# A change to a kernel

A Trainium2 kernel in raw Bass. Each change is traced through the code before it is run; then its result is given, and at the end why.

## The inputs

The reference program's inputs, by name, type and shape:

~~~text
x: float32 [10000, 768]
src: int32 [20000]
dst: int32 [20000]
L0_gnn_W0: float32 [768, 768]
L0_gnn_al0: float32 [12, 64]
L0_gnn_ar0: float32 [12, 64]
L0_gnn_b0: float32 [768]
L0_gnn_W1: float32 [768, 768]
L0_gnn_al1: float32 [12, 64]
L0_gnn_ar1: float32 [12, 64]
L0_gnn_b1: float32 [768]
L0_gnn_W2: float32 [768, 768]
L0_gnn_al2: float32 [1, 768]
L0_gnn_ar2: float32 [1, 768]
L0_gnn_b2: float32 [768]
L1_gnn_W1: float32 [1024, 768]
L1_gnn_att_src1: float32 [8, 128]
L1_gnn_att_dst1: float32 [8, 128]
L1_gnn_b1: float32 [1024]
L1_gnn_W2: float32 [768, 1024]
L1_gnn_att_src2: float32 [1, 768]
L1_gnn_att_dst2: float32 [1, 768]
L1_gnn_b2: float32 [768]
~~~

## The kernel

This version passes the check below. Parts that the changes do not touch are left out, as marked.

~~~python
from contextlib import ExitStack
import concourse.bass as bass
from concourse import mybir
ALU = mybir.AluOpType
ACT = mybir.ActivationFunctionType
F32 = mybir.dt.float32
I32 = mybir.dt.int32
AX = mybir.AxisListType.X
P = 128
NODES = 10000
TILES = (NODES + P - 1) // P
ROWS = TILES * P
EDGES = 20000
EC = (EDGES + P - 1) // P
EPAD = EC * P
D = 768
DW = 1024
SLOPE = 0.2
LN_EPS = 1e-5
FAR = 1 << 20
NONE = -2e30
FLOOR = -1e30
RSQRT_BITS = 0x5F3759DF
BUCKETS = 8
RING = 4
START, LEN, SELF, NODE, SRC = 0, 1, 2, 3, 4
ROW = 8
STEPS = TILES
FURTHER, TRIPLE, SEVERAL, SEVERAL_OF = (2 * TILES + k for k in (1, 2, 3, 4))
ZMAX = 1044
class Layer:
    def __init__(self, din, heads, dim, eps, residual):
        self.din, self.heads, self.dim = din, heads, dim
        self.out = heads * dim
        self.kc = din // P
        self.groups = 2 if self.out == D else 3
        self.width = -(-(self.out + 2 * heads) // (2 * self.groups)) * 2 * self.groups
        self.cols = self.width // self.groups
        self.eps, self.residual = eps, residual
LAYERS = [Layer(D, 12, 64, 1e-30, True), Layer(D, 12, 64, 1e-30, True), Layer(D, 1, 768, 1e-30, True),
          Layer(D, 8, 128, 1e-16, False), Layer(DW, 1, 768, 1e-16, False)]
AFTER = ["elu", "elu", "norm_x", "relu", "norm_y"]
class Tile:
    def __init__(self, t, par, use):
        self.t, self.par, self.use = t, par, use
    def ahead(self):
        return Tile(self.t + 1, 1 - self.par, self.use + self.par)
    def back(self, n):
        if n == 0:
            return self
        if (self.par + n) % 2 == self.par:
            return Tile(self.t - n, self.par, self.use - n // 2)
        if self.par == 1:
            return Tile(self.t - n, 0, self.use - (n - 1) // 2)
        return Tile(self.t - n, 1, self.use - (n + 1) // 2)
def tile_loop(eng, body, peel, tail=0):
    for t in range(peel):
        body(Tile(t, t % 2, t // 2))
    pairs = (TILES - peel - tail) // 2
    with eng.Fori(0, pairs) as i:
        for k in range(2):
            par = (peel + k) % 2
            body(Tile(i * 2 + (peel + k), par, i + (peel + k) // 2))
    for t in range(peel + 2 * pairs, TILES):
        body(Tile(t, t % 2, t // 2))
LAST = Tile(TILES - 1, (TILES - 1) % 2, (TILES - 1) // 2)
USES = [(TILES + 1) // 2, TILES // 2]
def gat_program(nc, x_tiles, x_rows, dst_ext, src_ext, edge_no, node_rows, ident_in, before_in,
                weights, lefts, rights, biases, turned_biases, out):
    with ExitStack() as ctx:
        def sb(name, shape, dt=F32):
            return ctx.enter_context(nc.sbuf_tensor(name, shape, dt))
        def sem(name):
            return ctx.enter_context(nc.semaphore(name))
        z_dram = [nc.dram_tensor(f"z{a}_rows", (ROWS, L.width), F32).ap() for a, L in enumerate(LAYERS)]
        y_dram = nc.dram_tensor("y_rows", (ROWS, D), F32).ap()
        node_tab = nc.dram_tensor("node_tab", (ROWS, ROW), I32).ap()
        place_tab = nc.dram_tensor("place_tab", (ROWS, ROW), I32).ap()
        w_sb = [sb(f"w{a}", [P, L.kc, L.width]) for a, L in enumerate(LAYERS)]
        near = sb("near", [P, 2, 4, ZMAX])
        acc = sb("acc", [P, 2, DW])
        expo = sb("expo", [P, DW])
        h = sb("h", [P, 2, DW])
        hT = sb("hT", [P, 2, DW])
        zout = sb("zout", [P, 2, ZMAX])
        bias = sb("bias", [P, D])
        bias_t = sb("bias_t", [P, 3, DW // P])
        resid = sb("resid", [P, 2, D])
        ident = sb("ident", [P, P])
        before = sb("before", [P, P])
# ... lines 91 to 93 left out
        dst_i = more_i[:, 0:3 * EC].rearrange("p (k c) -> p k c", k=3)
        src_i = sb("src_i", [P, 3, EC], I32)
        edge_i = sb("edge_i", [P, EC], I32)
        scans = sb("scans", [P, 5, EC])
        erow = more_i[:, 3 * EC:(ROW + 4) * EC].rearrange("p (c k) -> p c k", k=ROW + 1)
        lasts = sb("lasts", [P, 5])
        carried = sb("carried", [P, 4, P + 1])
        carry = sb("carry", [P, 4])
        counts = sb("counts", [P, 6, BUCKETS])
        rank_f = sb("rank_f", [P, TILES])
        rank_i = sb("rank_i", [P, 2, TILES], I32)
        stage = sb("stage", [P, RING, ROW + 1], I32)
        idx_tab = sb("idx_tab", [P, TILES, 4], I32)
# ... lines 107 to 132 left out
        xw_s = sb("xw_s", [P, 4, 12])
        xslot = sb("xslot", [P, 2])
        xmask = sb("xmask", [P, 2])
        stats = sb("stats", [P, 2, 6])
        mean_var = sb("mean_var", [P, 2, 2])
        rstd = sb("rstd", [P, 2, 4], I32)
        leftright = [near[:, 0, 0:2], near[:, 0, 2:4], near[:, 1, 0:2], h, resid]
        onehot = near[:, 1, 2, 0:BUCKETS * TILES]
        running = near[:, 1, 3, 0:BUCKETS * TILES]
        zeros = acc[:, 0, 0:EC]
        across = acc[:, 0, 2 * P:7 * P]
        most = scans[:, 0:2, :].rearrange("p q c -> p (q c)")
        erow_flat = erow[:].rearrange("p c k -> p (c k)")
        nload = erow_flat[:, 0:TILES * ROW].rearrange("p (c k) -> p c k", k=ROW)
        nrow = erow_flat[:, TILES * ROW:TILES * (2 * ROW + 1)].rearrange("p (c k) -> p c k", k=ROW + 1)
        one_row = expo[:, 0:BUCKETS * TILES]
        keep = expo[:, BUCKETS * TILES:BUCKETS * TILES + EC]
        etmp = acc[:, 1, 0:EC]
        wprod = acc[:, 0, :]
        zps = ctx.enter_context(nc.psum_tensor("zps", [P, 2, 3, 512], F32))
        tps = ctx.enter_context(nc.psum_tensor("tps", [P, 1024], F32))
# ... lines 154 to 165 left out
        wchain = sem("wchain")
# ... lines 167 to 173 left out
        w_ready = sem("w_ready")
# ... lines 175 to 192 left out
        gathered = [sem(f"gathered{i}") for i in range(2)]
        rows_used = sem("rows_used")
        dif_ready = sem("dif_ready")
        exp_ready = sem("exp_ready")
        xdif_ready = sem("xdif_ready")
        xexp_ready = sem("xexp_ready")
        gathered_more = [sem(f"gathered_more{i}") for i in range(2)]
        elu_biased = sem("elu_biased")
        extra_in = sem("extra_in")
        extra_used = sem("extra_used")
        src_in = sem("src_in")
        acc_ready = sem("acc_ready")
        elu_ready = sem("elu_ready")
        summed = sem("summed")
        h_ready = sem("h_ready")
        normed_ready = sem("normed_ready")
        turned = sem("turned")
        hT_ready = sem("hT_ready")
        mm_done = sem("mm_done")
        z_ready = sem("z_ready")
# ... lines 213 to 215 left out
        def alone(eng):
            eng.sem_inc(waits_met, 1)
        def heads_of(ap, L):
            return ap.rearrange("p (h d) -> p h d", h=L.heads)
        def over_dim(ap, L):
            return ap.unsqueeze(2).to_broadcast([P, L.heads, L.dim])
        @block.sync
        def _(sp):
            for k in range(3):
                sp.dma_start(dst_i[:, k, :], dst_ext[k:k + EPAD].rearrange("(p c) -> p c", c=EC)).then_inc(edges_in, 16)
                sp.dma_start(src_i[:, k, :], src_ext[k:k + EPAD].rearrange("(p c) -> p c", c=EC)).then_inc(edges_in, 16)
            sp.dma_start(edge_i[:], edge_no).then_inc(edges_in, 16)
            sp.dma_start(ident[:], ident_in).then_inc(consts_in, 16)
            sp.dma_start(before[:], before_in).then_inc(consts_in, 16)
            sp.dma_start(node_tab, node_rows).then_inc(rows_in, 16)
            def load_weights(a):
                L = LAYERS[a]
                sp.dma_start(w_sb[a][:, :, 0:L.out], weights[a].rearrange("(c p) n -> p c n", p=P)).then_inc(w_in[a], 16)
                sp.dma_start(leftright[a][:, 0, 0:L.out], lefts[a].to_broadcast([P, L.out])).then_inc(w_in[a], 16)
                sp.dma_start(leftright[a][:, 1, 0:L.out], rights[a].to_broadcast([P, L.out])).then_inc(w_in[a], 16)
            for k, a in enumerate(a for a in range(5) if not AFTER[a].startswith("norm")):
                sp.dma_start(bias_t[:, k, 0:LAYERS[a].out // P], turned_biases[k]).then_inc(bias_t_in, 16)
            def load_bias(a):
                L = LAYERS[a]
                sp.dma_start(bias[:], biases[a].to_broadcast([P, L.out])).then_inc(bias_in, 16)
            load_weights(0)
            for a in range(1, 5):
                load_weights(a)
            load_bias(2)
            def store_z0(T):
                sp.wait_ge(z_ready, T.t + 1)
                sp.dma_start(z_dram[0].rearrange("(t p) n -> t p n", p=P)[bass.ds(T.t, 1)].rearrange("t p n -> (t p) n"),
                             zout[:, T.par, 0:LAYERS[0].width]).then_inc(z0_out[T.par], 16)
            def move(T):
                if not (isinstance(T.t, int) and T.t < 2):
                    sp.wait_ge(mm_done, T.t - 1)
                sp.dma_start(hT[:, T.par, 0:D], x_tiles[bass.ds(T.t, 1)].rearrange("t p n -> (t p) n")).then_inc(x_in[T.par], 16)
                if not (isinstance(T.t, int) and T.t < 2):
                    store_z0(T.back(2))
            tile_loop(sp, move, 3)
            store_z0(LAST.back(1))
            store_z0(LAST)
            sp.wait_ge(rows_used, TILES * 3)
            load_bias(4)
        @block.tensor
        def _(pe):
            def products(a, T):
                L = LAYERS[a]
                for g in range(L.groups):
                    for c in range(L.kc):
                        mm = pe.matmul(zps[:, T.par, g, 0:L.cols], hT[:, T.par, c * P:(c + 1) * P],
                                       w_sb[a][:, c, g * L.cols:(g + 1) * L.cols],
                                       start=(c == 0), stop=(c == L.kc - 1))
                mm.then_inc(mm_done, 1)
            def first_layer(T):
                pe.wait_ge(x_in[T.par], (T.use + 1) * 16)
                if not (isinstance(T.t, int) and T.t < 2):
                    pe.wait_ge(z_ready, T.t - 1)
                products(0, T)
            pe.wait_ge(consts_in, 32)
            pe.wait_ge(lasts_ready, 1)
# ... lines 277 to 282 left out
            turn.then_inc(carry_turned, 1)
            pe.wait_ge(w_ready, 1)
            part = 43
            first_layer(Tile(0, 0, 0))
# ... lines 287 to 292 left out
            pe.matmul(tps[:, 0:BUCKETS], before[:], counts[:, 0, :], start=True, stop=True)
            pe.matmul(tps[:, 512:512 + BUCKETS], ones[:], counts[:, 0, :], start=True, stop=True).then_inc(counts_summed, 1)
            with pe.Fori(part // 2, TILES // 2) as i:
                first_layer(Tile(i * 2 + 1, 1, i))
                first_layer(Tile(i * 2 + 2, 0, i + 1))
            pe.wait_ge(lens_ready, 1)
            pe.transpose(tps[0:TILES, 0:P], len_tab[:, :, 0], ident[:]).then_inc(lens_turned, 1)
            pe.wait_ge(most_ready, 1)
            pe.transpose(tps[0:1, 512:512 + TILES], most[0:TILES, 0:1], ident[0:TILES, 0:TILES]).then_inc(most_turned, 1)
            pe.wait_ge(tables_ready, 1)
            for a in range(1, 5):
                L = LAYERS[a]
                base = (a - 1) * TILES
                def turn_h(T):
                    pe.wait_ge(h_ready, T.t + base + 1)
                    if not (isinstance(T.t, int) and T.t + base == 0):
                        pe.wait_ge(elu_biased if AFTER[a - 1] == "elu" else hT_ready, T.t + base)
                    for c in range(L.kc):
                        turn = pe.transpose(tps[:, c * P:(c + 1) * P], h[:, T.par, c * P:(c + 1) * P], ident[:])
                    turn.then_inc(turned, 1)
                def multiply(T):
                    pe.wait_ge(hT_ready, T.t + base + 1)
                    pe.wait_ge(z_ready, T.t + a * TILES - 1)
                    products(a, T)
                def step(T):
                    turn_h(T)
                    if not isinstance(T.t, int):
                        multiply(T.back(1))
                tile_loop(pe, step, 1)
                multiply(LAST)
            def residual_and_bias(T):
                pe.wait_ge(rows_used, T.t + 4 * TILES - 1)
                halves = [slice(g * (D // 2), (g + 1) * (D // 2)) for g in range(2)]
                for g, s in enumerate(halves):
                    pe.matmul(zps[:, T.par, g, 0:D // 2], ones[0:1, :], bias[0:1, s], start=True, stop=False)
                pe.wait_ge(resid_in[T.par], (T.use + (USES[T.par] + 1)) * 16)
                for g, s in enumerate(halves):
                    mm = pe.matmul(zps[:, T.par, g, 0:D // 2], ident[:], resid[:, T.par, s], start=False, stop=True)
                mm.then_inc(summed, 1)
            pe.wait_ge(z_ready, 5 * TILES)
            pe.wait_ge(bias_in, 32)
            tile_loop(pe, residual_and_bias, 1)
        @block.scalar
        def _(act):
            def take_z(a, T):
                L = LAYERS[a]
                act.wait_ge(mm_done, T.t + a * TILES + 1)
                act.activation(zout[:, T.par, 0:L.width].rearrange("p (g n) -> p g n", g=L.groups),
                               zps[:, T.par, 0:L.groups, 0:L.cols], ACT.Copy).then_inc(z_ready, 1)
            def first_layer(T):
                if not (isinstance(T.t, int) and T.t < 2):
                    act.wait_ge(z0_out[T.par], T.use * 16)
                take_z(0, T)
            tile_loop(act, first_layer, 3)
            act.wait_ge(tables_ready, 1)
            for a in range(5):
                L = LAYERS[a]
# ... lines 350 to 354 left out
                def weigh(T):
                    act.wait_ge(dif_ready, T.t + base + 1)
                    act.activation(p_s[:, T.par, :, 0:L.heads], dif[:, T.par, :, 0:L.heads], ACT.Exp).then_inc(exp_ready, 1)
                def weigh_extra(T):
                    with act.If(further > T.t):
                        n = act.value_load(sched[0:1, bass.ds(T.t, 1)], min_val=1, max_val=EDGES)
                        done = act.value_load(sched[0:1, bass.ds(T.t + STEPS, 1)], min_val=0, max_val=EDGES)
                        with act.Fori(0, n) as j:
                            act.wait_ge(xdif_ready, step_base + done + j + 1)
                            act.activation(xp_s[:, :, 0:L.heads], xdif[:, :, 0:L.heads], ACT.Exp).then_inc(xexp_ready, 1)
                def finish(T):
                    if AFTER[a].startswith("norm"):
                        norms = (TILES * (1 if a == 4 else 0)) + T.t
                        act.wait_ge(acc_ready, norms + 1)
                        v = mean_var[:, T.par, 1:2]
                        y, y2, vy2, c = (rstd[:, T.par, k:k + 1].bitcast(F32) for k in range(4))
                        at = norms * 14 + 2 * TILES
                        for k in range(3):
                            steps = [lambda: act.activation(y2, y, ACT.Square),
                                     lambda: act.activation(vy2, y2, ACT.Copy, scale=v),
                                     lambda: act.activation(c, vy2, ACT.Identity, scale=-0.5, bias=slots[:, 4:5]),
                                     lambda: act.activation(y, c, ACT.Copy, scale=y)]
                            for m, make in enumerate(steps):
                                make().then_inc(achain, 1)
                                act.wait_ge(achain, at + (4 * k + m + 1))
                        act.activation(y2, mean_var[:, T.par, 0:1], ACT.Copy, scale=y).then_inc(achain, 1)
                        act.wait_ge(achain, at + 13)
                        act.activation(vy2, y2, ACT.Copy, scale=-1.0).then_inc(achain, 1)
                        act.wait_ge(achain, at + 14)
                        if a == 2:
                            act.wait_ge(turned, T.t + base - 1)
                            if not (isinstance(T.t, int) and T.t < 2):
                                act.wait_ge(y_out[T.par], T.use * 16)
                        else:
                            act.wait_ge(y_out[T.par], (T.use + USES[T.par]) * 16)
                        act.activation(h[:, T.par, 0:D], acc[:, T.par, 0:D], ACT.Identity, scale=y, bias=vy2).then_inc(normed_ready, 1)
                        act.wait_ge(normed_ready, norms + 1)
                        if a == 2:
                            act.sem_inc(h_ready, 1)
                def take_h(T):
                    M = LAYERS[a + 1]
                    act.wait_ge(turned, T.t + base + 1)
                    act.wait_ge(mm_done, T.t + (a + 1) * TILES - 1)
                    if norm:
                        act.activation(hT[:, T.par, 0:M.din], tps[:, 0:M.din], ACT.Copy).then_inc(hT_ready, 1)
                    else:
                        func, k = (ACT.Relu, 2) if AFTER[a] == "relu" else (ACT.Identity, a)
                        for c in range(M.kc):
                            s = slice(c * P, (c + 1) * P)
                            ins = act.activation(hT[:, T.par, s], tps[:, s], func, bias=bias_t[:, k, c:c + 1])
                        ins.then_inc(hT_ready if AFTER[a] == "relu" else elu_biased, 1)
                    if AFTER[a] == "elu":
                        elus = T.t + base
                        act.wait_ge(elu_biased, elus + 1)
                        if not (isinstance(T.t, int) and elus == 0):
                            act.wait_ge(hT_ready, elus)
                        act.activation(relus[:, 0:D], hT[:, T.par, 0:D], ACT.Relu, scale=-1.0, bias=slots[:, 5:6]).then_inc(achain, 1)
                        act.wait_ge(achain, elus + 1)
                        act.activation(expo[:, 0:D], relus[:, 0:D], ACT.Exp, scale=-1.0).then_inc(elu_ready, 1)
                def free_and_take_z(T, first_two):
                    if not first_two:
                        act.wait_ge(z_out[T.par], (USES[T.par] * a + T.use) * 16)
                    take_z(a + 1, T)
                late = 1 if norm else 0
                def step(T):
                    weigh_extra(T)
                    if not (isinstance(T.t, int) and T.t == TILES - 1):
                        weigh(T.ahead())
                    if norm:
                        finish(T)
                    if a < 4:
                        if not (isinstance(T.t, int) and T.t < late):
                            take_h(T.back(late))
                        if not (isinstance(T.t, int) and T.t < 2 + late):
                            free_and_take_z(T.back(2 + late), isinstance(T.t, int) and T.t < 4 + late)
# ... lines 430 to 438 left out
        def _(pool):
            def scatter(ncols, before_cols, table):
                def column(c, j):
                    pool.wait_ge(staged, c + before_cols + 1)
                    alone(pool)
                    pool.indirect_dma_start(
                        out=table, out_offset=bass.IndirectOffsetOnAxis(ap=stage[:, j, ROW:ROW + 1], axis=0),
                        in_=stage[:, j, 0:ROW], in_offset=None, bounds_check=ROWS - 1, oob_is_err=False,
                    ).then_inc(ring_out[j], 16)
# ... lines 448 to 462 left out
            def rows_of(table, target, index, signal):
                pool.indirect_dma_start(
                    out=target, out_offset=None, in_=table,
                    in_offset=bass.IndirectOffsetOnAxis(ap=index, axis=0),
                    bounds_check=ROWS - 1, oob_is_err=False).then_inc(signal, 16)
            def to_rows(table, source, index, signal):
                pool.indirect_dma_start(
                    out=table, out_offset=bass.IndirectOffsetOnAxis(ap=index, axis=0),
                    in_=source, in_offset=None, bounds_check=ROWS - 1, oob_is_err=False).then_inc(signal, 16)
            for a in range(5):
                L = LAYERS[a]
# ... lines 474 to 487 left out
                def fetch(T):
                    if isinstance(T.t, int) and T.t < 2:
                        if a:
                            pool.wait_ge(rows_used, base)
                    else:
                        pool.wait_ge(rows_used, T.t + base - 1)
                        alone(pool)
                    pool.tensor_copy(gidx[:, T.par, :], idx_tab[:, bass.ds(T.t, 1), :].rearrange("p t k -> p (t k)")).then_inc(gcopied, 1)
                    pool.tensor_copy(glen[:], len_tab[:, bass.ds(T.t, 1), :].rearrange("p t k -> p (t k)")).then_inc(gcopied, 1)
                    pool.tensor_copy(gslot[:], slots[:, 2:4]).then_inc(gcopied, 1)
                    pool.wait_ge(gcopied, (T.t + base + 1) * 3)
                    alone(pool)
                    if norm:
# ... lines 501 to 537 left out
                def spread_z(T):
                    pool.wait_ge(z_ready, T.t + base + TILES + 1)
                    alone(pool)
                    pool.tensor_copy(sidx[:, T.par, :], idx_tab[:, bass.ds(T.t, 1), 0:1].rearrange("p t k -> p (t k)")).then_inc(scopied, 1)
                    pool.wait_ge(scopied, T.t + base + 1)
                    alone(pool)
                    to_rows(z_dram[a + 1], zout[:, T.par, 0:LAYERS[a + 1].width], sidx[:, T.par, :], z_out[T.par])
                def spread_y(T):
                    pool.wait_ge(normed_ready, T.t + norms + 1)
                    alone(pool)
                    pool.tensor_copy(yidx[:, T.par, :], idx_tab[:, bass.ds(T.t, 1), 0:1].rearrange("p t k -> p (t k)")).then_inc(ycopied, 1)
                    pool.wait_ge(ycopied, T.t + norms + 1)
                    alone(pool)
                    to_rows(y_dram if a == 2 else out, h[:, T.par, 0:D], yidx[:, T.par, :], y_out[T.par])
                lag = 5 if norm else 4
                def step(T):
                    fetch(T)
                    fetch_further(T)
                    if norm and not (isinstance(T.t, int) and T.t < 3):
                        spread_y(T.back(3))
                    if a < 4 and not (isinstance(T.t, int) and T.t < lag):
                        spread_z(T.back(lag))
# ... lines 560 to 569 left out
        def _(dve):
            chained = [0]
            def link(ins):
                ins.then_inc(chain, 1)
                chained[0] += 1
                dve.wait_ge(chain, chained[0])
            link(dve.memset(acc[:], 0.0))
            link(dve.memset(one_row[:], 1.0))
            link(dve.memset(ones[:], 1.0))
            link(dve.memset(carried[:], 0.0))
            for k in range(4):
                link(dve.memset(slots[:, k:k + 1], float(k + 1)))
            link(dve.memset(slots[:, 4:5], 1.5))
            link(dve.memset(slots[:, 5:6], -1.0))
            for a, L in enumerate(LAYERS):
                used = L.out + 2 * L.heads
                if used < L.width:
                    link(dve.memset(w_sb[a][:, :, used:L.width], 0.0))
            dve.wait_ge(edges_in, 16 * 7)
            prv, dst, nxt = dst_i[:, 0, :], dst_i[:, 1, :], dst_i[:, 2, :]
            link(dve.tensor_tensor(keep[:], dst, prv, ALU.is_equal))
            link(dve.tensor_tensor_scan(scans[:, 0, :], keep[:], zeros, 1.0, ALU.mult, ALU.add))
            for q in range(4):
                said = edge_i[:] if q == 0 else src_i[:, q - 1, :]
                link(dve.tensor_tensor(etmp[:], said, keep[:], ALU.mult))
                link(dve.tensor_tensor(etmp[:], said, etmp[:], ALU.subtract))
# ... lines 596 to 618 left out
            link(dve.tensor_tensor(etmp[:], edge_i[:], etmp[:], ALU.subtract))
            link(dve.scalar_tensor_tensor(erow[:, :, LEN], etmp[:], 1.0, scans[:, 1, :], ALU.add, ALU.subtract))
            link(dve.tensor_tensor(etmp[:], dst, nxt, ALU.is_equal))
            link(dve.scalar_tensor_tensor(erow[:, :, ROW], etmp[:], float(FAR), dst, ALU.mult, ALU.add))
            wchained = [0]
            def wlink(ins, at):
                ins.then_inc(wchain, 1)
                dve.wait_ge(wchain, at)
            def score_columns(a):
                L = LAYERS[a]
                dve.wait_ge(w_in[a], 48)
                with dve.Fori(0, L.kc) as c:
                    for side in range(2):
                        w = w_sb[a][:, bass.ds(c, 1), :].rearrange("p t n -> p (t n)")
                        at = c * 4 + (wchained[0] + side * 2)
                        wlink(dve.tensor_tensor(wprod[:, 0:L.out], w[:, 0:L.out], leftright[a][:, side, 0:L.out], ALU.mult), at + 1)
                        wlink(dve.tensor_reduce(w[:, L.out + side * L.heads:L.out + (side + 1) * L.heads],
                                                heads_of(wprod[:, 0:L.out], L), AX, ALU.add), at + 2)
                wchained[0] += 4 * L.kc
            score_columns(0)
            dve.sem_inc(w_ready, 1)
            def stage_rows(source, ncols, before_cols):
                def column(c, j, turn):
                    if not (isinstance(turn, int) and turn == 0):
                        dve.wait_ge(ring_out[j], turn * 16)
                    dve.tensor_copy(stage[:, j, :], source[:, bass.ds(c, 1), :].rearrange("p t k -> p (t k)")).then_inc(staged, 1)
                earlier = [ring_uses(before_cols, j) for j in range(RING)]
                for j in range(RING):
                    column(j, j, earlier[j])
                with dve.Fori(1, ncols // RING) as r:
                    for j in range(RING):
                        column(r * RING + j, j, r + earlier[j])
                for j in range(ncols % RING):
                    column(ncols // RING * RING + j, j, ncols // RING + earlier[j])
# ... lines 653 to 655 left out
            for k in range(BUCKETS):
                link(dve.tensor_scalar(onehot[:, k * TILES:(k + 1) * TILES], nload[:, :, LEN], float(BUCKETS - 1),
                                       float(BUCKETS - 1 - k), ALU.min, ALU.is_equal))
            dve.tensor_reduce(counts[:, 0, :], onehot.rearrange("p (k c) -> p k c", k=BUCKETS), AX, ALU.add).then_inc(counted, 1)
            link(dve.tensor_tensor_scan(running, one_row[:, 0:BUCKETS * TILES], onehot, 0.0, ALU.mult, ALU.add))
            dve.wait_ge(counted, 1)
# ... lines 662 to 670 left out
            for k in range(BUCKETS):
                s = slice(k * TILES, (k + 1) * TILES)
                link(dve.scalar_tensor_tensor(running[:, s], running[:, s], counts[:, 5, k:k + 1], onehot[:, s],
                                              ALU.add, ALU.mult))
            link(dve.tensor_reduce(rank_f[:], running.rearrange("p (k c) -> p c k", k=BUCKETS), AX, ALU.add))
            link(dve.tensor_scalar(rank_i[:, 0, :], rank_f[:], -1.0, None, ALU.add))
            link(dve.tensor_scalar(rank_i[:, 1, :], rank_i[:, 0, :], 7, None, ALU.logical_shift_right))
            link(dve.tensor_scalar(rank_i[:, 0, :], rank_i[:, 0, :], P - 1, None, ALU.bitwise_and))
            link(dve.scalar_tensor_tensor(nrow[:, :, ROW], rank_i[:, 0, :], float(TILES), rank_i[:, 1, :], ALU.mult, ALU.add))
            stage_rows(nrow, TILES, EC)
            for a in range(1, 5):
                score_columns(a)
            link(dve.memset(near[:], 0.0))
            dve.wait_ge(bias_t_in, 16 * 3)
            link(dve.tensor_scalar(bias_t[:, 0:2, 0:D // P], bias_t[:, 0:2, 0:D // P], -1.0, None, ALU.add))
            dve.wait_ge(places_in, 16)
            link(dve.tensor_copy(idx_tab[:, :, 0], nload[:, :, NODE]))
# ... lines 688 to 697 left out
            dve.wait_ge(lens_turned, 1)
            dve.tensor_reduce(most[0:TILES, 0:1], tps[0:TILES, 0:P], AX, ALU.max).then_inc(most_ready, 1)
            dve.wait_ge(most_turned, 1)
            link(dve.memset(sched[:], 0))
# ... lines 702 to 720 left out
            for a in range(5):
                L = LAYERS[a]
                H = L.heads
                norm = AFTER[a].startswith("norm")
                base = a * TILES
                further = dve.value_load(sched[0:1, FURTHER:FURTHER + 1], min_val=0, max_val=TILES)
                several = dve.value_load(sched[0:1, SEVERAL:SEVERAL + 1], min_val=0, max_val=TILES)
                several_of = [dve.value_load(sched[0:1, SEVERAL_OF + i:SEVERAL_OF + i + 1], min_val=0, max_val=TILES) for i in range(2)]
                triple = dve.value_load(sched[0:1, TRIPLE:TRIPLE + 1], min_val=0, max_val=TILES)
                total = dve.value_load(sched[0:1, STEPS + TILES:STEPS + TILES + 1], min_val=0, max_val=EDGES)
                step_base = total * a
                per_tile = [0]
                kept = expo if norm else acc[:, 0]
                keeps_before = sum(1 for M in LAYERS[:a] if M.residual)
                if norm:
                    dve.wait_ge(bias_in, 16 if a == 2 else 32)
                if a == 3:
                    for i in range(2):
                        dve.wait_ge(y_out[i], 16 * USES[i])
                def weighted(T, target, rows, weight):
                    if H == 1:
                        return [lambda: dve.scalar_tensor_tensor(target, rows, weight, target, ALU.mult, ALU.add)]
                    product = near[:, T.par, 1, 0:L.out]
                    return [lambda: dve.tensor_tensor(heads_of(product, L), heads_of(rows, L), over_dim(weight, L), ALU.mult),
                            lambda: dve.tensor_tensor(target, target, product, ALU.add)]
                def times(ap, n):
                    return ap.unsqueeze(1).to_broadcast([P, n, H])
                def total_of(T):
                    return (acc if norm else h)[:, T.par, 0:L.out]
                def own_er(T):
                    return near[:, T.par, 0, L.out + H:L.out + 2 * H]
                def linker(signal, start, here):
                    def link(ins):
                        ins.then_inc(signal, 1)
                        here[0] += 1
                        dve.wait_ge(signal, start + here[0])
                    return link
                def scores(T):
                    here = [0]
                    link = linker(schain, (T.t + base) * 5, here)
                    alone(dve)
                    with dve.If(several > T.t):
                        dve.wait_ge(gathered_more[T.par], (several_of[T.par] * a + T.use) * 32 + 32)
                        alone(dve)
                    dve.wait_ge(gathered[T.par], (T.use * 2 + (rows_before[T.par] + 2)) * 16)
                    rows = near[:, T.par]
                    e = e_s[:, :, 0:H]
                    link(dve.tensor_tensor(e, rows[:, :, L.out:L.out + H], times(own_er(T), 4), ALU.add))
                    link(dve.scalar_tensor_tensor(e, e, SLOPE, e, ALU.mult, ALU.max))
                    link(dve.tensor_tensor(e, e, mask_tab[:, bass.ds(T.t, 1), :].rearrange("p t k -> p (t k)").unsqueeze(2).to_broadcast([P, 4, H]), ALU.add))
                    link(dve.scalar_tensor_tensor(half[:, :, 0:H], e_s[:, 0:2, 0:H], FLOOR, e_s[:, 2:4, 0:H], ALU.max, ALU.max))
                    link(dve.tensor_tensor(m_s[:, T.par, 0:H], half[:, 0, 0:H], half[:, 1, 0:H], ALU.max))
                    assert here[0] == 5
                    dve.tensor_tensor(dif[:, T.par, :, 0:H], e, times(m_s[:, T.par, 0:H], 4), ALU.subtract).then_inc(dif_ready, 1)
                def sums(T, link):
                    total_ = total_of(T)
                    rows = near[:, T.par]
                    dve.wait_ge(exp_ready, T.t + base + 1)
                    p4 = p_s[:, T.par, :, 0:H]
                    link(dve.scalar_tensor_tensor(half[:, :, 0:H], p4[:, 0:2, :], L.eps / 2, p4[:, 2:4, :], ALU.add, ALU.add))
# ... lines 781 to 787 left out
                    if norm and not (isinstance(T.t, int) and T.t + 2 * (a == 4) < 2):
                        dve.wait_ge(normed_ready, T.t + (TILES * (1 if a == 4 else 0) - 1))
                    if not norm and (a > 0 or not (isinstance(T.t, int) and T.t < 2)):
                        dve.wait_ge(turned, T.t + base - 1)
                    alone(dve)
                    def weigh_rows(n):
                        view = rows[:, 0:n, 0:L.out].rearrange("p k (h d) -> p k h d", h=H)
                        return dve.tensor_tensor(view, view, w_s[:, 0:n, 0:H].unsqueeze(3).to_broadcast([P, n, H, L.dim]), ALU.mult)
                    def sum_rows(n):
# ... lines 797 to 810 left out
                        for k, make in enumerate(todo[:-1]):
                            make().then_inc(nchain, 1)
                            dve.wait_ge(nchain, (T.t + base) * 4 + (k + 1))
                        todo[-1]().then_inc(nchain, 5 - len(todo))
                    with dve.If(several > T.t):
                        with dve.If(triple > T.t):
# ... lines 817 to 822 left out
                            with dve.If(further > T.t):
                                dve.wait_ge(nchain, (T.t + base) * 4 + 4)
                                n = dve.value_load(sched[0:1, bass.ds(T.t, 1)], min_val=1, max_val=EDGES)
                                done = dve.value_load(sched[0:1, bass.ds(T.t + STEPS, 1)], min_val=0, max_val=EDGES)
# ... lines 827 to 833 left out
                    with dve.Else():
                        sum_rows(2)
                    dve.wait_ge(nchain, (T.t + base) * 4 + 4)
                X_LINKS = [23, 23, 21, 20, 21]
                def extra_step(T, done, j):
# ... lines 839 to 851 left out
                    link(dve.tensor_tensor(xdif[:, 0:2, 0:H], e, times(m1, 2), ALU.subtract))
                    dve.tensor_tensor(xdif[:, 2, 0:H], m0, m1, ALU.subtract).then_inc(xdif_ready, 1)
                    dve.wait_ge(xexp_ready, step_base + done + j + 1)
                    link(dve.tensor_copy(m0, m1))
# ... lines 856 to 881 left out
                def settle(T, link):
                    v = total_of(T)
                    if a == 2:
                        dve.wait_ge(resid_in[T.par], T.use * 16 + 16)
                        link(dve.tensor_tensor(v, v, resid[:, T.par, :], ALU.add))
                    if norm:
                        for g in range(2):
                            link(dve.bn_stats(stats[:, g, :], v[:, g * (D // 2):(g + 1) * (D // 2)]))
                        alone(dve)
                        mv, guess = mean_var[:, T.par, :], rstd[:, T.par, 0:1]
                        link(dve.bn_aggr(mv, stats[:].rearrange("p g s -> p (g s)")))
                        link(dve.tensor_scalar(mv[:, 1:2], mv[:, 1:2], LN_EPS, None, ALU.add))
                        link(dve.tensor_scalar(guess, mv[:, 1:2].bitcast(I32), 1, None, ALU.logical_shift_right))
                        dve.tensor_scalar(guess, guess, -1.0, float(RSQRT_BITS), ALU.mult, ALU.add).then_inc(acc_ready, 1)
                    else:
                        dve.sem_inc(h_ready, 1)
                    dve.sem_inc(rows_used, 1)
                def finish(T):
                    if AFTER[a] == "elu":
                        dve.wait_ge(elu_ready, T.t + base + 1)
                        dve.scalar_tensor_tensor(hT[:, T.par, 0:D], hT[:, T.par, 0:D], -1.0, expo[:, 0:D], ALU.max, ALU.add).then_inc(hT_ready, 1)
                def tile(T):
                    here = [0]
                    link = linker(chain, T.t * per_tile[0] + links_before, here)
                    sums(T, link)
                    settle(T, link)
                    if not (isinstance(T.t, int) and T.t == TILES - 1):
                        scores(T.ahead())
                    if not (isinstance(T.t, int) and T.t == 0):
                        finish(T.back(1))
                    per_tile[0] = here[0]
                scores(Tile(0, 0, 0))
                tile_loop(dve, tile, 4, 1)
                finish(LAST)
                links_before += TILES * per_tile[0]
                for i in range(2):
                    rows_before[i] += 2 * USES[i]
def ring_uses(cols, j):
    return cols // RING + (1 if j < cols % RING else 0)
_WEIGHTS = ["L0_gnn_W0", "L0_gnn_W1", "L0_gnn_W2", "L1_gnn_W1", "L1_gnn_W2"]
_LEFTS = ["L0_gnn_al0", "L0_gnn_al1", "L0_gnn_al2", "L1_gnn_att_src1", "L1_gnn_att_src2"]
_RIGHTS = ["L0_gnn_ar0", "L0_gnn_ar1", "L0_gnn_ar2", "L1_gnn_att_dst1", "L1_gnn_att_dst2"]
_BIASES = ["L0_gnn_b0", "L0_gnn_b1", "L0_gnn_b2", "L1_gnn_b1", "L1_gnn_b2"]
def kernel(**inputs):
# ... lines 926 to 930 left out
    def give(name, a):
        a = np.ascontiguousarray(a)
        arrays["in_" + name] = a
        aps[name] = nc.dram_tensor("in_" + name, a.shape, mybir.dt.from_np(a.dtype), kind="ExternalInput").ap()
# ... lines 935 to 946 left out
    turned = [a for a in range(5) if not AFTER[a].startswith("norm")]
# ... lines 948 to 956 left out
    out = nc.dram_tensor("out_rows", (ROWS, D), F32, kind="ExternalOutput").ap()
# ... lines 958 to 963 left out
~~~

## The check

Each version is built for the chip and then run in the instruction-level simulator with its race detector on. The run must end, and the outputs must be finite and agree with the reference within bounds. A version can fail by a data race, a semaphore race, a deadlock, NaN or inf, wrong values, a read of memory that it has not written, or a refusal by the build. The simulator fills memory that was never written with NaN and refuses most reads of bytes that still belong to an earlier tile.

## Change 1, to the kernel above

~~~diff
--- before.py
+++ after.py
@@ -4,6 +4,7 @@
 ALU = mybir.AluOpType
 ACT = mybir.ActivationFunctionType
 F32 = mybir.dt.float32
+F32R = mybir.dt.float32r
 I32 = mybir.dt.int32
 AX = mybir.AxisListType.X
 P = 128
@@ -37,8 +38,10 @@
         self.width = -(-(self.out + 2 * heads) // (2 * self.groups)) * 2 * self.groups
         self.cols = self.width // self.groups
         self.eps, self.residual = eps, residual
+        self.size = self.kc * self.width
 LAYERS = [Layer(D, 12, 64, 1e-30, True), Layer(D, 12, 64, 1e-30, True), Layer(D, 1, 768, 1e-30, True),
           Layer(D, 8, 128, 1e-16, False), Layer(DW, 1, 768, 1e-16, False)]
+SPLIT = (3, 4)
 AFTER = ["elu", "elu", "norm_x", "relu", "norm_y"]
 class Tile:
     def __init__(self, t, par, use):
@@ -76,12 +79,26 @@
         y_dram = nc.dram_tensor("y_rows", (ROWS, D), F32).ap()
         node_tab = nc.dram_tensor("node_tab", (ROWS, ROW), I32).ap()
         place_tab = nc.dram_tensor("place_tab", (ROWS, ROW), I32).ap()
-        w_sb = [sb(f"w{a}", [P, L.kc, L.width]) for a, L in enumerate(LAYERS)]
+        odd = max(LAYERS[0].size + LAYERS[1].size, 2 * LAYERS[3].size)
+        even = max(LAYERS[2].size, 2 * LAYERS[4].size)
+        places = {"odd": odd, "even": even, "turned": 4 * DW}
+        with ExitStack() as whole_names:
+            whole = {n: whole_names.enter_context(nc.sbuf_tensor(f"whole_{n}", [P, size], F32)) for n, size in places.items()}
+        halves = {n: sb(f"halves_{n}", [P, size], F32R) for n, size in places.items()}
+        def weights_at(names, a, at):
+            L = LAYERS[a]
+            return names["even" if a in (2, 4) else "odd"][:, at:at + L.size].rearrange("p (c n) -> p c n", c=L.kc)
+        w_sb = [weights_at(whole, a, LAYERS[0].size if a == 1 else 0) for a in range(5)]
+        w_lo = {a: weights_at(halves, a, 0) for a in SPLIT}
+        w_hi = {a: weights_at(halves, a, LAYERS[a].size) for a in SPLIT}
+        def turned_at(names, at):
+            return names["turned"][:, at:at + 2 * DW].rearrange("p (q n) -> p q n", q=2)
+        hT, hT_hi = turned_at(whole, 0), turned_at(halves, 0)
+        hT_full, hT_lo = turned_at(whole, 2 * DW), turned_at(halves, 2 * DW)
         near = sb("near", [P, 2, 4, ZMAX])
         acc = sb("acc", [P, 2, DW])
         expo = sb("expo", [P, DW])
         h = sb("h", [P, 2, DW])
-        hT = sb("hT", [P, 2, DW])
         zout = sb("zout", [P, 2, ZMAX])
         bias = sb("bias", [P, D])
         bias_t = sb("bias_t", [P, 3, DW // P])
@@ -97,7 +114,7 @@
         scans = sb("scans", [P, 5, EC])
         erow = more_i[:, 3 * EC:(ROW + 4) * EC].rearrange("p (c k) -> p c k", k=ROW + 1)
         lasts = sb("lasts", [P, 5])
-        carried = sb("carried", [P, 4, P + 1])
+        carried = acc[:, 1, 2 * P:6 * P + 4].rearrange("p (q n) -> p q n", q=4)
         carry = sb("carry", [P, 4])
         counts = sb("counts", [P, 6, BUCKETS])
         rank_f = sb("rank_f", [P, TILES])
@@ -136,7 +153,7 @@
         stats = sb("stats", [P, 2, 6])
         mean_var = sb("mean_var", [P, 2, 2])
         rstd = sb("rstd", [P, 2, 4], I32)
-        leftright = [near[:, 0, 0:2], near[:, 0, 2:4], near[:, 1, 0:2], h, resid]
+        leftright = [near[:, 0, 0:2], near[:, 0, 2:4], near[:, 1, 0:2], acc, resid]
         onehot = near[:, 1, 2, 0:BUCKETS * TILES]
         running = near[:, 1, 3, 0:BUCKETS * TILES]
         zeros = acc[:, 0, 0:EC]
@@ -197,7 +214,8 @@
         xdif_ready = sem("xdif_ready")
         xexp_ready = sem("xexp_ready")
         gathered_more = [sem(f"gathered_more{i}") for i in range(2)]
-        elu_biased = sem("elu_biased")
+        hi_ready = sem("hi_ready")
+        tps_read = sem("tps_read")
         extra_in = sem("extra_in")
         extra_used = sem("extra_used")
         src_in = sem("src_in")
@@ -231,6 +249,8 @@
             def load_weights(a):
                 L = LAYERS[a]
                 sp.dma_start(w_sb[a][:, :, 0:L.out], weights[a].rearrange("(c p) n -> p c n", p=P)).then_inc(w_in[a], 16)
+            def load_sides(a):
+                L = LAYERS[a]
                 sp.dma_start(leftright[a][:, 0, 0:L.out], lefts[a].to_broadcast([P, L.out])).then_inc(w_in[a], 16)
                 sp.dma_start(leftright[a][:, 1, 0:L.out], rights[a].to_broadcast([P, L.out])).then_inc(w_in[a], 16)
             for k, a in enumerate(a for a in range(5) if not AFTER[a].startswith("norm")):
@@ -238,9 +258,9 @@
             def load_bias(a):
                 L = LAYERS[a]
                 sp.dma_start(bias[:], biases[a].to_broadcast([P, L.out])).then_inc(bias_in, 16)
-            load_weights(0)
-            for a in range(1, 5):
+            for a in range(3):
                 load_weights(a)
+                load_sides(a)
             load_bias(2)
             def store_z0(T):
                 sp.wait_ge(z_ready, T.t + 1)
@@ -255,13 +275,27 @@
             tile_loop(sp, move, 3)
             store_z0(LAST.back(1))
             store_z0(LAST)
-            sp.wait_ge(rows_used, TILES * 3)
+            for a in SPLIT:
+                sp.wait_ge(mm_done, TILES * (a - 1))
+                load_weights(a)
+                sp.wait_ge(rows_used, TILES * (a - 1))
+                load_sides(a)
             load_bias(4)
         @block.tensor
         def _(pe):
             def products(a, T):
                 L = LAYERS[a]
                 for g in range(L.groups):
+                    if a in SPLIT:
+                        cols = slice(g * L.cols, (g + 1) * L.cols)
+                        for c in range(L.kc):
+                            s = slice(c * P, (c + 1) * P)
+                            lo, hi = hT_lo[:, T.par, s], hT_hi[:, T.par, s]
+                            wlo, whi = w_lo[a][:, c, cols], w_hi[a][:, c, cols]
+                            for k, (left, right) in enumerate([(lo, whi), (hi, wlo), (hi, whi)]):
+                                mm = pe.matmul(zps[:, T.par, g, 0:L.cols], left, right,
+                                               start=(c == 0 and k == 0), stop=(c == L.kc - 1 and k == 2))
+                        continue
                     for c in range(L.kc):
                         mm = pe.matmul(zps[:, T.par, g, 0:L.cols], hT[:, T.par, c * P:(c + 1) * P],
                                        w_sb[a][:, c, g * L.cols:(g + 1) * L.cols],
@@ -306,7 +340,7 @@
                 def turn_h(T):
                     pe.wait_ge(h_ready, T.t + base + 1)
                     if not (isinstance(T.t, int) and T.t + base == 0):
-                        pe.wait_ge(elu_biased if AFTER[a - 1] == "elu" else hT_ready, T.t + base)
+                        pe.wait_ge(tps_read, T.t + base)
                     for c in range(L.kc):
                         turn = pe.transpose(tps[:, c * P:(c + 1) * P], h[:, T.par, c * P:(c + 1) * P], ident[:])
                     turn.then_inc(turned, 1)
@@ -318,6 +352,8 @@
                     turn_h(T)
                     if not isinstance(T.t, int):
                         multiply(T.back(1))
+                if a in SPLIT:
+                    pe.wait_ge(w_ready, a - 1)
                 tile_loop(pe, step, 1)
                 multiply(LAST)
             def residual_and_bias(T):
@@ -395,17 +431,21 @@
                     M = LAYERS[a + 1]
                     act.wait_ge(turned, T.t + base + 1)
                     act.wait_ge(mm_done, T.t + (a + 1) * TILES - 1)
+                    full = hT_full if a + 1 in SPLIT else hT
                     if norm:
-                        act.activation(hT[:, T.par, 0:M.din], tps[:, 0:M.din], ACT.Copy).then_inc(hT_ready, 1)
+                        act.activation(full[:, T.par, 0:M.din], tps[:, 0:M.din], ACT.Copy).then_inc(tps_read, 1)
                     else:
                         func, k = (ACT.Relu, 2) if AFTER[a] == "relu" else (ACT.Identity, a)
                         for c in range(M.kc):
                             s = slice(c * P, (c + 1) * P)
-                            ins = act.activation(hT[:, T.par, s], tps[:, s], func, bias=bias_t[:, k, c:c + 1])
-                        ins.then_inc(hT_ready if AFTER[a] == "relu" else elu_biased, 1)
+                            ins = act.activation(full[:, T.par, s], tps[:, s], func, bias=bias_t[:, k, c:c + 1])
+                        ins.then_inc(tps_read, 1)
+                    if a + 1 in SPLIT:
+                        act.wait_ge(tps_read, T.t + base + 1)
+                        act.activation(hT_hi[:, T.par, 0:M.din], full[:, T.par, 0:M.din], ACT.Copy).then_inc(hi_ready, 1)
                     if AFTER[a] == "elu":
                         elus = T.t + base
-                        act.wait_ge(elu_biased, elus + 1)
+                        act.wait_ge(tps_read, elus + 1)
                         if not (isinstance(T.t, int) and elus == 0):
                             act.wait_ge(hT_ready, elus)
                         act.activation(relus[:, 0:D], hT[:, T.par, 0:D], ACT.Relu, scale=-1.0, bias=slots[:, 5:6]).then_inc(achain, 1)
@@ -581,7 +621,7 @@
                 link(dve.memset(slots[:, k:k + 1], float(k + 1)))
             link(dve.memset(slots[:, 4:5], 1.5))
             link(dve.memset(slots[:, 5:6], -1.0))
-            for a, L in enumerate(LAYERS):
+            for a, L in enumerate(LAYERS[:3]):
                 used = L.out + 2 * L.heads
                 if used < L.width:
                     link(dve.memset(w_sb[a][:, :, used:L.width], 0.0))
@@ -627,14 +667,24 @@
             def score_columns(a):
                 L = LAYERS[a]
                 dve.wait_ge(w_in[a], 48)
+                products = expo if a in SPLIT else wprod
                 with dve.Fori(0, L.kc) as c:
                     for side in range(2):
                         w = w_sb[a][:, bass.ds(c, 1), :].rearrange("p t n -> p (t n)")
                         at = c * 4 + (wchained[0] + side * 2)
-                        wlink(dve.tensor_tensor(wprod[:, 0:L.out], w[:, 0:L.out], leftright[a][:, side, 0:L.out], ALU.mult), at + 1)
+                        wlink(dve.tensor_tensor(products[:, 0:L.out], w[:, 0:L.out], leftright[a][:, side, 0:L.out], ALU.mult), at + 1)
                         wlink(dve.tensor_reduce(w[:, L.out + side * L.heads:L.out + (side + 1) * L.heads],
-                                                heads_of(wprod[:, 0:L.out], L), AX, ALU.add), at + 2)
+                                                heads_of(products[:, 0:L.out], L), AX, ALU.add), at + 2)
                 wchained[0] += 4 * L.kc
+            def split_weights(a):
+                L = LAYERS[a]
+                score_columns(a)
+                flat = lambda w: w.rearrange("p c n -> p (c n)")
+                used = L.out + 2 * L.heads
+                wlink(dve.memset(w_sb[a][:, :, used:L.width], 0.0), wchained[0] + 1)
+                wlink(dve.tensor_copy(flat(w_hi[a]), flat(w_sb[a])), wchained[0] + 2)
+                dve.tensor_tensor(flat(w_lo[a]), flat(w_sb[a]), flat(w_hi[a]).bitcast(F32), ALU.subtract).then_inc(w_ready, 1)
+                wchained[0] += 2
             score_columns(0)
             dve.sem_inc(w_ready, 1)
             def stage_rows(source, ncols, before_cols):
@@ -678,7 +728,7 @@
             link(dve.tensor_scalar(rank_i[:, 0, :], rank_i[:, 0, :], P - 1, None, ALU.bitwise_and))
             link(dve.scalar_tensor_tensor(nrow[:, :, ROW], rank_i[:, 0, :], float(TILES), rank_i[:, 1, :], ALU.mult, ALU.add))
             stage_rows(nrow, TILES, EC)
-            for a in range(1, 5):
+            for a in (1, 2):
                 score_columns(a)
             link(dve.memset(near[:], 0.0))
             dve.wait_ge(bias_t_in, 16 * 3)
@@ -730,6 +780,7 @@
                 total = dve.value_load(sched[0:1, STEPS + TILES:STEPS + TILES + 1], min_val=0, max_val=EDGES)
                 step_base = total * a
                 per_tile = [0]
+                late = 2 if norm else 1
                 kept = expo if norm else acc[:, 0]
                 keeps_before = sum(1 for M in LAYERS[:a] if M.residual)
                 if norm:
@@ -900,6 +951,10 @@
                     if AFTER[a] == "elu":
                         dve.wait_ge(elu_ready, T.t + base + 1)
                         dve.scalar_tensor_tensor(hT[:, T.par, 0:D], hT[:, T.par, 0:D], -1.0, expo[:, 0:D], ALU.max, ALU.add).then_inc(hT_ready, 1)
+                    elif a + 1 in SPLIT:
+                        dve.wait_ge(hi_ready, T.t + base - 2 * TILES + 1)
+                        dve.tensor_tensor(hT_lo[:, T.par, 0:L.out], hT_full[:, T.par, 0:L.out],
+                                          hT_hi[:, T.par, 0:L.out].bitcast(F32), ALU.subtract).then_inc(hT_ready, 1)
                 def tile(T):
                     here = [0]
                     link = linker(chain, T.t * per_tile[0] + links_before, here)
@@ -907,12 +962,16 @@
                     settle(T, link)
                     if not (isinstance(T.t, int) and T.t == TILES - 1):
                         scores(T.ahead())
-                    if not (isinstance(T.t, int) and T.t == 0):
-                        finish(T.back(1))
+                    if not (isinstance(T.t, int) and T.t < late):
+                        finish(T.back(late))
                     per_tile[0] = here[0]
                 scores(Tile(0, 0, 0))
                 tile_loop(dve, tile, 4, 1)
-                finish(LAST)
+                for n in range(late - 1, -1, -1):
+                    finish(LAST.back(n))
+                if a + 2 in SPLIT:
+                    dve.wait_ge(hT_ready, TILES * (a + 1))
+                    split_weights(a + 2)
                 links_before += TILES * per_tile[0]
                 for i in range(2):
                     rows_before[i] += 2 * USES[i]
~~~

### Trace

1. Diff in order.
 - `F32R` is added, with `Layer.size` and `SPLIT = (3, 4)`.
 - Weights become views of `whole_odd`/`whole_even` (F32). `halves_*` (F32R) follow after `whole_*` leave their context. `hT`, `hT_hi`, `hT_full`, `hT_lo` are views of the `turned` pair.
 - `carried` moves to `acc[:, 1, 256:772]`; `leftright[3]` moves from `h` to `acc`.
 - Semaphore `elu_biased` is replaced by `hi_ready` and `tps_read`.
 - SP: `load_sides` is split off; layers 3 and 4 load late.
 - PE: three F32R products for layers 3 and 4, a `tps_read` wait, a `w_ready` wait.
 - ACT: `take_h` writes `full`, then `hT_hi`.
 - DVE: pad memsets only for layers 0 to 2, `split_weights`, `finish` makes `hT_lo`, with `late` 2 or 1.

2. Space. Widths are 792, 792, 772, 1044, 772; kc is 6, 6, 6, 6, 8. Sizes are 4752, 4752, 4632, 6264, 6176. So odd = max(9504, 12528) = 12528, even = 12352, turned = 4096, sum 28976 floats. Before: 26576 + 2048 for `hT` + 516 for `carried` = 29140. If the freed range is reused, use falls by 656 bytes a partition. Both dicts iterate in the same order with the same byte sizes, so the `halves_*` tensors fall on their `whole_*` twins under stack allocation. That the builder lets a handle be used after its context closes is not printed; it remains a residual doubt.

3. Are the aliases meant to coincide? `w_lo[3]` is at 0, exactly over `w_sb[3]`; `w_hi[3]` is at 6264, ending at 12528. `w_hi[4]` is 6176 to 12352. `hT_hi` lies on `hT`; `hT_lo` lies on `hT_full`. The two subtractions are therefore elementwise in place, with identical shape and start.

4. `carried` in `acc` row 1, columns 256 to 771. `etmp` is row 1, 0 to 156; `across`, `zeros`, `wprod` are row 0. `link(dve.memset(acc[:], 0.0))` precedes its own memset, linked. No printed setup write meets it.

5. Weight reload. `sp.wait_ge(mm_done, TILES * (a - 1))` is 158 for layer 3: layers 0 and 1 have multiplied 79 tiles each, so w0 and w1 are dead. For layer 4 it is 237, when w2 is dead. `w_hi[3]` is written by DVE after `w_in[3]` reaches 48, hence after the same point. Every one of the three DMAs is counted in 48, the full total.

6. Can `load_sides(3)` into `acc` hit live data? It waits `rows_used` 158, which DVE reaches in `settle` of the last tile of layer 1. There `kept` is `acc[:, 0]`, and `sums` ends with the wait on `nchain`. Layer 2 makes `acc` its total, but `split_weights(3)` stands before layer 2 on DVE and waits for 48; its reads are linked by `wlink`. For layer 4, `resid` is last read in `settle` of layer 2 under `link`, before `rows_used` 237. Pool's layer 4 fetch waits `rows_used` 316 for its first tiles, beyond the split. The exact uses of `kept` are in partly left out `sums` and `extra_step`.

7. `expo` as the product buffer: ACT wrote it last in layer 1, and DVE read it in `finish`. `dve.wait_ge(hT_ready, TILES * (a + 1))` is 158 after layer 1 and 237 after layer 2; `finish` increments once per tile, giving exactly these. The Trainium skill's VectorE page warns that the pipeline drain is no read-after-write fence; here the semaphore waits supply it.

8. `wchain` values. After layers 0, 1, 2 the counter is 24, 48, 72. Layer 3 scoring ends at 96; memset waits 97, copy waits 98, the subtraction goes to `w_ready`; `wchained` becomes 98. Layer 4 begins at 99, adds 32 to reach 130, then 131, 132. Consistent. `w_ready` is 1, 2, 3, matching PE's `a - 1` of 2 and 3.
 Coverage: columns 0:1024 are loaded, 1024:1040 scored, 1040:1044 zeroed; layer 4 has 768, 770, 772. No NaN column remains.

9. `tps_read` counts. ACT increments once per `take_h` in layers 0 to 3. PE's `T.t + base` asks for all previous tiles, so tps is read before the overwrite. ACT's own wait `T.t + base + 1` closes the read of `full` after its write. `hT_ready` now comes from DVE only; PE's `T.t + base + 1` fits 79 per layer.

10. Old buffer reuse at a layer change: TILES is 79, so tile 78 and the next tile 0 both have par 0. `take_h` for layer 2 tile 0 waits `mm_done` 236, one short of tile 78. Does ACT overwrite `hT[:, 0]` under it? It also waits `turned` 159, and PE issues that transpose after `multiply(LAST)`. The TensorE page states that matmuls complete in program order, so `turned` covers it.
 Middle trip, T = 10 in layer 2: ACT waits `mm_done` 237 + 9, so tile 8 is multiplied, which freed `hT_hi` and `hT_lo` of par 0. DVE's read of `hT_full` for tile 8 preceded `hT_ready`, hence that multiply.

11. Does `finish` deadlock in layer 2? DVE tile 10 finishes tile 8 and waits `hi_ready` 9. ACT does `take_h(8)` in step 9, after `weigh(10)` (scores from DVE tile 9), `finish(9)` (acc from tile 9), and `mm_done` through tile 6. Multiply 6 needs `hT_ready` for tile 6, made in DVE tile 8. ACT `finish(9)` also needs `y_out` of tile 7, Pool step 10, whose fetch needs `rows_used` through tile 8, already settled. With `late` 1 that tile 10 would wait for step 10's `take_h(9)`, also behind `finish(10)`; 2 gives more slack.
 Layer 3: `take_h(9)` is in step 9 after `weigh(10)`, whose scores come in tile 9. `hi_ready` there wants 79 + T + 1, matching. At the end, `finish(77)` and `finish(78)` run before `split_weights(4)`; ACT's tail is left out (430 to 438), but `take_h(78)` needs only `turned` for 78 and multiply 76, both reachable.

12. PE's `w_ready` wait before layer 3: DVE needs `w_in[3]`, SP needs `mm_done` 158 and `rows_used` 158, all reached with PE's layer 2 finished. SP then needs 237 for layer 4, also finished. `load_bias(4)` comes afterwards, still before DVE's layer 4 wait of 32. No cycle.

13. Operand legality: both matmul operands are F32R, written with F32R outputs by ACT copy, DVE copy and DVE subtraction, so rounded values feed PE. Outputs are 348 and 386 fp32, even, each inside a bank. One start at `c == 0 and k == 0` and one stop per group. Bitcasts keep 4 bytes. hi·hi + lo·hi + hi·lo drops only lo·lo, a tiny product. The Trainium skill does not say further F32R rules.

14. Riskiest new access: `hT_hi` and `hT_lo` overwriting what PE still reads; ACT's `mm_done` wait with `turned` closes it. Remaining doubt lies in the closed `whole_*` handles and unseen `kept` uses. No fault followed from the printed lines; the forecast is a pass.

Verdict before the run: it passes the check (chance of passing: 77 in 100).

### Result

The version passed the check.

## Why change 1 passed

A near version failed with a data race:

~~~text
RaceCondition: Single-core race (core 0)
WRITE(expo) without proper synchronization with prior op READ(expo) which is DVE instruction #2829, but this WRITE is only synchronized with DVE instructions through #2828.
Prior Instruction I-12845 : DVE TensorScalarPtr wait:S[elu_ready]>=158 out=[dt.float32@whole_turned_set:[[4096, 128], [1, 768]]] in=[dt.float32@whole_turned_set:[[4096, 128], [1, 768]], -1, dt.float32@expo_set:[[1024, 128], [1, 768]]] op0=AluOpType.max reverse0=False op1=AluOpType.add reverse1=False apply_transpose=False is_tensor_scalar_addr=False is_scalar_tensor_tensor=True is_tensor_tensor_scan=False negate_second_output=False  update:S[hT_ready]++1
[cut]
~~~

From that version to this one:

~~~diff
--- before.py
+++ after.py
@@ -971,4 +971,5 @@
                     finish(LAST.back(n))
                 if a + 2 in SPLIT:
+                    dve.wait_ge(hT_ready, TILES * (a + 1))
                     split_weights(a + 2)
                 links_before += TILES * per_tile[0]
~~~

The weakest place is `expo`. For layers 3 and 4 the change makes it the scoring scratch, `products = expo if a in SPLIT else wprod`. The last reader before the layer 3 scoring is `finish(LAST)` of layer 1, which adds `expo[:, 0:D]` into `hT`.

The other waits in front of the write do not cover that read. `w_in[3]` at 48 follows `mm_done` 158 and `rows_used` 158. The first ends with layer 1's products; the second is raised in `settle`, before `finish(LAST)`.

The near version lacked `dve.wait_ge(hT_ready, TILES * (a + 1))`. Its message names the read: the wait on `elu_ready` is 158 = 78 + 79 + 1, and it increments `hT_ready`. It is DVE instruction #2829, while the write is ordered only through #2828. The writing instruction is cut off; likely it is the first `tensor_tensor` of `score_columns(3)`.

The added wait is 158 after layer 1 and is met only when that read has completed. The rule, that a DVE write needs a wait or an explicit drain that covers an earlier DVE read of the same bytes, is inferred from the message. The VectorE page measures only read-after-write, so it does not settle this write-after-read.

On a chip. No chip run of this version is shown, and a pass in the simulator leaves that open.

The trace in hindsight. The forecast was right. Step 7 decided it: it names the `expo` read in `finish` and closes it with the `hT_ready` wait, 158 after layer 1. Its 237 after layer 2 is counted right, but `finish` of layer 2 reads `hT_full` and `hT_hi`, not `expo`; the `expo` use in layer 2 is `kept = expo if norm`, which step 7 does not name. Its cited read-after-write warning is a neighbouring hazard; the pair is write-after-read. Step 14 ranks `hT_hi` and `hT_lo` riskiest, while the near version broke on `expo`. Recounted and holding: 28976 against 29140 floats, `wchain` 98 and 132, `mm_done` 236 with `turned` 159. The pass settles, for the simulator, the closed `whole_*` handles of step 2 and the `kept` uses of steps 6 and 14, which rested on partly left-out `sums` and `extra_step`. Step 11 also rested on a left-out ACT tail.

To carry over. When a change reuses an existing buffer as scratch between two layers, find its last reader, on the same engine too, and check that a wait or an explicit drain that covers that read comes before the first new write.
